# A change to a kernel

A Trainium2 kernel in raw Bass. Each change is traced through the code before it is run; then its result is given, and at the end why.

## The inputs

From the reference program:

~~~python
kernel_name = 'mk_seq_preln_d2_jaxref_r4_515e0a'
~~~

The reference program's inputs, by name, type and shape:

~~~text
L0_attn_x: float32 [4, 1024, 256]
L0_attn_W_in: float32 [256, 1024]
L0_attn_W_A: float32 [512, 16]
L0_attn_W_B: float32 [512, 16]
L0_attn_W_C: float32 [512, 16]
L0_attn_W_out: float32 [512, 256]
L0_attn_norm_w: float32 [512]
L0_ffn_gate_w: float32 [8, 256]
L0_ffn_gate_b: float32 [8]
L0_ffn_w1: float32 [8, 256, 512]
L0_ffn_b1: float32 [8, 512]
L0_ffn_w2: float32 [8, 512, 256]
L0_ffn_b2: float32 [8, 256]
L1_attn_W_qkv: float32 [768, 256]
L1_attn_W_o: float32 [256, 256]
L1_ffn_Wr: float32 [256, 16]
L1_ffn_Wg: float32 [16, 256, 128]
L1_ffn_Wu: float32 [16, 256, 128]
L1_ffn_Wd: float32 [16, 128, 256]
L1_ffn_Sg: float32 [256, 256]
L1_ffn_Su: float32 [256, 256]
L1_ffn_Sd: float32 [256, 256]
~~~

## The kernel

This version passes the check below. Parts that the changes do not touch are left out, as marked.

~~~python
import concourse.bass as bass
from concourse import mybir
from contextlib import ExitStack
FP32 = mybir.dt.float32
FP32R = mybir.dt.float32r
BF16 = mybir.dt.bfloat16
U32 = mybir.dt.uint32
ALU = mybir.AluOpType
ACT = mybir.ActivationFunctionType
AXX = mybir.AxisListType.X
P = 128
H = P // 2
BATCH, SEQ, DM = 4, 1024, 256
TOK = BATCH * SEQ
NT = TOK // P
TPB = SEQ // P
KD = DM // P
LN_EPS = 1e-5
DI, NS = 512, 16
KI = DI // P
NH, HD = 16, 16
RMS_EPS = 1.1920929e-07
class Chain:
    def __init__(self, eng, sem, per_tile):
        self.eng, self.sem, self.per, self.k, self.base = eng, sem, per_tile, 0, 0
    def at(self, t):
        assert self.k in (0, self.per), (self.k, self.per)
        self.base, self.k = t * self.per, 0
    def step(self, ins):
        ins.then_inc(self.sem, 1)
        self.k += 1
        return ins
    def wait(self):
        self.eng.wait_ge(self.sem, self.base + self.k)
    def link(self, ins):
        self.step(ins)
        self.wait()
# ... lines 38 to 42 left out
def wait(eng, sem, value):
    if not isinstance(value, int) or value > 0:
        eng.wait_ge(sem, value)
# ... lines 46 to 49 left out
def interleaved(eng, tiles, steps, unroll=2):
    lags = max(lag for lag, _ in steps)
    first = -(-(lags + 2) // unroll) * unroll
    def at(tau):
        for lag, step in steps:
            if 0 <= tau - lag < tiles:
                step(tau - lag, (tau - lag) // unroll, (tau - lag) % unroll)
# ... lines 57 to 67 left out
    c["ident"] = ident = sb("ident", [P, P])
    c["one"] = one = sb("one", [P, 1])
# ... lines 70 to 109 left out
CAP = TOK + P
G = 2
NG = NT // G
def front(nc, sb, pb, sem, c, x_in, w_in_dram, w_abc_dram, w_out_dram, norm_w_dram, x1_dram, w_gate_dram, gate_b_dram,
          gathered, kept, E, fetch):
    ident, mhalf, one, neg_one, causal4 = c["ident"], c["mhalf"], c["one"], c["neg_one"], c["causal4"]
# ... lines 116 to 119 left out
    n_list = 2 * NT + E - 1
    prob_all, tile_list = kept["prob"], kept["tiles"]
    best_all, pos_f_all, moved = kept["best_at"], kept["pos_f"], kept["moved"]
# ... lines 123 to 128 left out
    x_t = sb("x_t", [P, 3, B4, DM])
# ... lines 130 to 132 left out
    rstd = sb("rstd", [P, B4])
    xn = sb("xn", [P, B4, DM])
    xnt = sb("xnt", [P, 2, KD, P])
# ... lines 136 to 169 left out
    total = sb("total", [P, B4])
    inv = sb("inv", [P, B4])
    best = sb("best", [P, B4, 8])
    best_at = sb("best_at", [P, B4, 8], U32)
# ... lines 174 to 179 left out
    pos_f = sb("pos_f", [P, B4, 2])
    pos = sb("pos", [P, 2, B4, 2], U32)
    experts = kept["experts"]
    zeros = sb("zeros", [P, DM])
    earlier = sb("earlier", [P, P], BF16)
    all_ones = sb("all_ones", [P, P], BF16)
    region = sb("region", [P, E])
    count = sb("count", [P, E])
    count_i = sb("count_i", [P, E], U32)
    n_tiles = sb("n_tiles", [P, E])
    one_e = sb("one_e", [P, E])
    end = sb("end", [P, E])
# ... lines 192 to 198 left out
    ps_y = pb("ps_y", [P, KI, P])
# ... lines 200 to 209 left out
    w_in_loaded, w_abc_loaded, w_out_loaded, w_gate_loaded, w_steps, zeroed, set_up = (sem("p_" + n) for n in (
        "w_in_loaded", "w_abc_loaded", "w_out_loaded", "w_gate_loaded", "w_steps", "zeroed", "set_up"))
    x_loaded = [sem(f"p_x_loaded{s}") for s in range(3)]
# ... lines 213 to 229 left out
    scattered = c["moved"]["r0_scattered"]
# ... lines 231 to 238 left out
    def live(ch):
        return 0 <= ch < C
    with nc.Block() as block:
        @block.sync
        def _(sp):
            def load(ch):
                wait(sp, x1_ready, B4 * (ch - 2))
                sp.dma_start(x_t[:, ch % 3], chunk(x_in, ch)).then_inc(x_loaded[ch % 3], 16)
            def store(ch):
                sp.wait_ge(x1_ready, B4 * (ch + 1))
                sp.dma_start(chunk(x1_dram, ch), x1[:, ch % 2]).then_inc(x1_stored[ch % 2], 16)
# ... lines 250 to 283 left out
            def gate(k, b):
                n = B4 * k + b
                pool.wait_ge(gated_ready, n + 1)
                pool.wait_ge(sig_ready, 2 * n + 2)
                nc.gpsimd.tensor_tensor(xi[:, k % 2, b, :], xi[:, k % 2, b, :], sig_z[:, n % 2, :],
                                        ALU.mult).then_inc(xi_ready, 1)
# ... lines 290 to 369 left out
            def gate(k, b):
                n = B4 * k + b
                dve.wait_ge(sig_ready, 2 * n + 1)
                wait(dve, st_done, k - 1)
                nc.vector.tensor_tensor(xi[:, k % 2, b, :], ps_h[0][:], sig_a[:, n % 2, :], ALU.mult).then_inc(gated_ready, 1)
# ... lines 375 to 704 left out
        def _(pe):
# ... lines 706 to 932 left out
            pe.wait_ge(entry_ready, 2)
            for i in range(2):
# ... lines 935 to 941 stand in the diff
    blocks, w_down, b_down = down
# ... lines 943 to 953 stand in the diff
    ps_x = pb(name + "ps_x", [P, KD, P])
    ps_h = [pb(f"{name}ps_h{s}", [P, width]) for s in range(2)]
    ps_ht = [pb(f"{name}ps_ht{s}", [P, blocks, P]) for s in range(2)]
    ps_y = [pb(f"{name}ps_y{s}", [P, DM]) for s in range(2)]
    x_loaded = [sem(f"{name}x_loaded{s}") for s in range(RING)]
    stored = [sem(f"{name}stored{s}") for s in range(RING)]
    xt_done, xt_ready, h_done, sig_ready, gated, h_ready, ht_done, ht_ready, y_done, y_ready = (sem(name + n) for n in (
# ... lines 961 to 966 left out
    def live(t):
        return 0 <= t < n_list
    with nc.Block() as block:
        @block.sync
        def _(sp):
            row = {}
            def load(t):
# ... lines 974 to 982 stand in the diff
            def look_up(t):
                expert.update(enumerate(entries(pe, t, 0, E - 1), t))
            def turn_x(t):
                pe.wait_ge(x_loaded[t % RING], 16 * (t // RING) + 16)
# ... lines 987 to 990 left out
            def go_up(t):
                pe.wait_ge(xt_ready, t + 1)
                wait(pe, h_ready, t - 1)
                for j in range(KD):
                    last = nc.tensor.matmul(ps_h[t % 2][:], xt[:, t % 2, j, :], w_up[:, j, bass.ts(expert[t], width)],
                                            start=(j == 0), stop=(j == KD - 1))
                last.then_inc(h_done, 1)
# ... lines 998 to 1003 left out
            def go_down(t):
                pe.wait_ge(ht_ready, t + 1)
                wait(pe, y_ready, t - 1)
                for j in range(blocks):
                    last = nc.tensor.matmul(ps_y[t % 2][:], ht[:, t % 2, j, :], w_down[:, j, bass.ts(expert[t], DM)],
                                            start=(j == 0), stop=(j == blocks - 1))
                last.then_inc(y_done, 1)
# ... lines 1011 to 1024 left out
        def _(dve):
            expert = {}
            def hide(t):
# ... lines 1028 to 1031 left out
                if relu:
                    nc.vector.tensor_tensor(h[:, t % 2, :], ps_h[t % 2][:], b_up[:, bass.ts(expert[t], width)], ALU.add).then_inc(h_ready, 1)
                else:
                    dve.wait_ge(sig_ready, t + 1)
                    nc.vector.tensor_tensor(act_g[:, t % 2, :], ps_h[t % 2][:, 0:hidden], sig[:, t % 2, :], ALU.mult).then_inc(gated, 1)
                    dve.wait_ge(gated, t + 1)
                    nc.vector.tensor_tensor(h[:, t % 2, :], ps_h[t % 2][:, hidden:2 * hidden], act_g[:, t % 2, :], ALU.mult).then_inc(h_ready, 1)
            def finish(t):
                dve.wait_ge(y_done, t + 1)
                wait(dve, stored[t % RING], 16 * (t // RING))
                if b_down is not None:
                    nc.vector.tensor_tensor(y[:, t % RING, :], ps_y[t % 2][:], b_down[:, bass.ts(expert[t], DM)], ALU.add).then_inc(y_ready, 1)
                else:
                    nc.vector.tensor_copy(y[:, t % RING, :], ps_y[t % 2][:]).then_inc(y_ready, 1)
            dve.wait_ge(*weights)
            for i in range(n_list + 3):
                late(dve, i)
                if live(i - 1):
                    hide(i - 1)
                if live(i - 3):
                    finish(i - 3)
        @block.scalar
        def _(act):
            def copy_x(t):
                act.wait_ge(xt_done, t + 1)
                wait(act, h_done, t - 1)
                nc.scalar.activation(xt[:, t % 2], ps_x[:], ACT.Copy).then_inc(xt_ready, 1)
            def sigmoid(t):
                act.wait_ge(h_done, t + 1)
                wait(act, gated, t - 1)
                nc.scalar.activation(sig[:, t % 2, :], ps_h[t % 2][:, 0:hidden], ACT.Sigmoid).then_inc(sig_ready, 1)
            def copy_h(t):
                act.wait_ge(ht_done, t + 1)
                wait(act, y_done, t - 1)
                nc.scalar.activation(ht[:, t % 2], ps_ht[t % 2][:], ACT.Relu if relu else ACT.Copy).then_inc(ht_ready, 1)
            def store(t):
                act.wait_ge(y_ready, t + 1)
                act.dma_start(outputs[t * P:(t + 1) * P, :], y[:, t % RING, :]).then_inc(stored[t % RING], 16)
            for i in range(n_list + 4):
                if live(i):
                    copy_x(i)
                if not relu and live(i - 1):
# ... lines 1074 to 1083 stand in the diff
    TG = J * P
    groups = NT // J
    QK = 2 * DM
# ... lines 1087 to 1092 left out
    turn = sb("d_turn", [P, 2, SEQ])
    x_t = sb("d_x", [P, 2, J, DM])
    ye = sb("d_ye", [P, 2, J, 2, DM])
# ... lines 1096 to 1100 left out
    rstd = sb("d_rstd", [P, J])
    bias = sb("d_bias", [P, J])
    xn = sb("d_xn", [P, J, DM])
    xnt = sb("d_xnt", [P, KD, TG])
# ... lines 1105 to 1109 left out
    ps_xnt = pb("d_ps_xnt", [P, KD, TG])
# ... lines 1111 to 1119 left out
    x_loaded = [sem(f"d_x_loaded{s}") for s in range(2)]
    gathered = c["moved"]["d_gathered"]
# ... lines 1122 to 1126 left out
    def turned(g, n, part):
        first = part * QK + n // 2 * DM
        return qkt_dram[first:first + DM, bass.ts(g, TG)].rearrange("(h e i) t -> e h i t", e=2, i=HI)[n % 2]
    def live(g):
        return 0 <= g < groups
    with nc.Block() as block:
        @block.sync
        def _(sp):
            def load(g):
                wait(sp, x2_ready, J * (g - 1))
                sp.dma_start(x_t[:, g % 2], rows(x_dram, g)).then_inc(x_loaded[g % 2], 16)
# ... lines 1138 to 1165 left out
        def _(pool):
            def gather(g, tiles):
                wait(pool, x2_ready, J * (g - 1))
                for j in tiles:
                    for i in range(2):
                        nc.gpsimd.indirect_dma_start(
                            out=ye[:, g % 2, j, i, :], out_offset=None, in_=outputs[:, :],
                            in_offset=bass.IndirectOffsetOnAxis(ap=kept["pos"][:, J * g + j, i:i + 1], axis=0)).then_inc(gathered[g % 2], 16)
# ... lines 1174 to 1352 left out
QW = 2 * P
# ... lines 1354 to 1362 left out
def attention(nc, sb, pb, sem, c, q_first, k_first, first_loaded, qkt_dram, v_dram, heads_dram, inv_dram, fetch):
    ident = c["ident"]
    pairs = BATCH * PAIRS
    NC = TPB
    VR = HD + 1
    KS = 4 * HD
    STC = 4 * P
    area = sum((NC - kc) * P for kc in range(NC))
    NST = area // STC
# ... lines 1372 to 1387 left out
    HALF = NC // 2
# ... lines 1389 to 1397 left out
    region = {(kc, h): (max(kc, HALF * h) * P, (HALF * (h + 1) - max(kc, HALF * h)) * P)
              for kc in range(NC) for h in range(kc // HALF, 2)}
    order = [[(0, 0)], [(0, 1)], [(1, 1)], [(2, 1)], [(3, 1)], [(4, 1)], [(1, 0), (3, 0)], [(2, 0), (6, 1)], [(5, 1), (7, 1)]]
    chunks, place, diagonals = [], {}, []
# ... lines 1402 to 1431 left out
    filled, set_up = sem("t_filled"), sem("t_set_up")
    qk_loaded = [first_loaded] + [sem(f"t_qk_loaded{s}") for s in range(1, RINGQ)]
    row_loaded = [sem(f"t_row_loaded{s}") for s in range(RINGQ)]
    stored = [sem(f"t_stored{s}") for s in range(2)]
# ... lines 1436 to 1450 left out
    def live(p):
        return 0 <= p < pairs
    with nc.Block() as block:
        @block.sync
        def _(sp):
            def load(p):
                wait(sp, st_done, NX * (p - RINGQ) + NX)
                load_heads(sp, p, qs[p % RINGQ], ks[p % RINGQ], qkt_dram, qk_loaded[p % RINGQ])
# ... lines 1459 to 1468 left out
            def store(p):
                sp.wait_ge(att_ready, p + 1)
                sp.dma_start(heads_dram[p], att[:, p % 2, :]).then_inc(stored[p % 2], 16)
# ... lines 1472 to 1535 left out
        def _(dve):
            nc.vector.memset(row_max[:], 0.0).then_inc(filled, 1)
            nc.vector.memset(ks[0][KS:P].bitcast(FP32), 1.0).then_inc(filled, 1)
            nc.vector.memset(ps_o[:], 0.0).then_inc(filled, 1)
            dve.wait_ge(set_up, 1)
            for p in range(pairs):
                wait(dve, maxt_done, p - 1)
                for x, (head, qc, k0, keys) in enumerate(row_pieces[p % 2]):
                    dve.wait_ge(s_done, NP * p + x + 1)
                    at = head * NC + qc
                    final = k0 + keys == (qc + 1) * P
                    if k0:
                        dve.wait_ge(piece_ready, NP * p + x - 1)
                    floor = first_max[:, p % 2, at:at + 1] if k0 else -3.0e38
                    to = (row_max if final else first_max)[:, p % 2, at:at + 1]
                    masks = later[:, STC + P - keys:] if final else later[:, 0:keys]
                    nc.vector.tensor_tensor_reduce(out=seen[:, (NP * p + x) % (RS + 1), 0:keys], in0=bank_of(p, x)[:, 0:keys], in1=masks, scale=1.0,
                                                   scalar=floor, op0=ALU.add, op1=ALU.max, accum_out=to).then_inc(piece_ready, 1)
            dve.wait_ge(sums_loaded, 16 * (BATCH - 1))
            nc.vector.reciprocal(sums, sums).then_inc(inv_ready, 1)
        @block.scalar
        def _(act):
# ... lines 1558 to 1562 left out
            def exponentials(p, i):
# ... lines 1564 to 1566 left out
                base = (i % NST) * STC
                nc.scalar.activation(probs[:, p % 2, i // NST, base:base + STC], ps_st[(NX * p + i) % RT][:], ACT.Exp,
                                     scale=HD ** -0.5).then_inc(exp_ready, 1)
# ... lines 1570 to 1586 left out
        def _(pe):
# ... lines 1588 to 1618 left out
            def average(p, r):
# ... lines 1620 to 1622 left out
                steps = [lane[r] for lane in lanes]
# ... lines 1624 to 1627 left out
                for g, (head, kc, q0, width, col) in enumerate(steps):
                    _, at, first = place[kc, q0 // STC]
# ... lines 1630 to 1640 left out
            for step in range(LAST):
# ... lines 1642 to 1651 left out
                        piece(p, x)
                if j in avg_at and live(q - 1):
# ... lines 1654 to 1659 stand in the diff
    return inv_dram[b * PAIRS:(b + 1) * PAIRS].rearrange("p w (c q) -> (p w c) q", q=P)
def back(nc, sb, pb, sem, c, E, heads_dram, inv_dram, res_dram, gathered, w_o_dram, w_gate_dram, total, xnt,
# ... lines 1662 to 1668 stand in the diff
    w_gate = sb("k_w_gate", [P, KD, E])
    sums = sb("k_sums", [P, P])
    inv = sb("k_inv", [P, P])
# ... lines 1672 to 1674 left out
    res = sb("k_res", [P, R, G, DM])
    stats = sb("k_stats", [P, G, 6])
    mean_var = sb("k_mean_var", [P, 2, G, 2])
# ... lines 1678 to 1684 stand in the diff
    both = sb("k_both", [P, G + 1, E], BF16)
    free_row = sb("k_free_row", [P, E])
    row = sb("k_row", [P, G, E])
# ... lines 1688 to 1694 stand in the diff
    count = sb("k_count", [P, E])
    count_i = sb("k_count_i", [P, E], U32)
    n_tiles = sb("k_n_tiles", [P, E])
    one_e = sb("k_one_e", [P, E])
    end = sb("k_end", [P, E])
# ... lines 1700 to 1706 left out
    ps_xnt = [pb(f"k_ps_xnt{s}", [P, KD, G * P]) for s in range(2)]
# ... lines 1708 to 1712 left out
    (w_o_loaded, w_loaded, sums_loaded, inv_ready, inv_stored, set_up, scaled_ready, wo_done, x_ready, ln_steps, var_ready,
     rstd_ready, bias_ready, xn_ready, xt_done, xt_ready, logits_done,
     logits_taken, best_ready, top_steps, both_ready, rank_done, row_ready, place_steps, pos_ready, shifted_ready,
     exp_ready, list_steps, entry_ready, list_done, list_ready, padded) = (sem("n_" + n) for n in (
        "w_o_loaded", "w_loaded", "sums_loaded", "inv_ready", "inv_stored", "set_up", "scaled_ready", "wo_done", "x_ready",
        "ln_steps", "var_ready", "rstd_ready", "bias_ready", "xn_ready", "xt_done", "xt_ready", "logits_done", "logits_taken", "best_ready", "top_steps", "both_ready", "rank_done",
        "row_ready", "place_steps", "pos_ready", "shifted_ready", "exp_ready", "list_steps", "entry_ready", "list_done",
# ... lines 1720 to 1725 stand in the diff
        @block.sync
        def _(sp):
            def load(g):
                s, batch, w = g % R, g // 4, g % 4
                if g == NG - 4:
                    sp.wait_ge(inv_stored, 16)
                wait(sp, x_ready, g - R + 1)
                pairs = slice(batch * PAIRS, (batch + 1) * PAIRS)
                for kd, part in ((0, 3 - w), (1, w)):
                    cols = slice(kd * QW, (kd + 1) * QW)
                    sp.dma_start(headst[:, s, kd, :], heads_dram[pairs, part * 32:part * 32 + HD, cols]).then_inc(x_loaded[s], 16)
                    sp.dma_start(inv_t[:, s, kd, :], inv_dram[pairs, part:part + 1, cols]
                                 .broadcast_to([PAIRS, HD, QW])).then_inc(x_loaded[s], 16)
                sp.dma_start(res[:, s], res_dram[g * G * P:(g + 1) * G * P, :].rearrange("(j p) n -> p j n", p=P)).then_inc(x_loaded[s], 16)
# ... lines 1740 to 1743 left out
            for g in range(3, NG):
                if g == 7:
# ... lines 1746 to 1752 stand in the diff
            for e0 in range(0, E, 4):
                rows = nc.values_load_multi_w_load_instructions(
                    pad_row[0:1, e0:e0 + 4], engines=[sp.engine], min_val=0, max_val=(E - 1) * CAP + TOK,
                    skip_runtime_bounds_check_because="a row is a region's start and a count of at most all tokens")[1]
                for at in rows:
                    sp.dma_start(gathered[bass.ds(at, P), :], zeros[:]).then_inc(padded, 16)
            sp.wait_ge(padded, 32 * E)
        @block.gpsimd
        def _(pool):
            for tile, value in ((zeros, 0.0), (one_e, 1.0), (earlier, 1.0), (all_ones, 1.0), (both, 0.0)):
                nc.gpsimd.memset(tile[:], value).then_inc(set_up, 1)
            for tile, step, n in ((experts, 1, E), (free_row, CAP, E), (region, CAP, E)):
                nc.gpsimd.iota(tile[:], pattern=[[step, n]], base=0, channel_multiplier=0,
# ... lines 1766 to 1772 stand in the diff
                pool.wait_ge(var_ready, g + 1)
                wait(pool, xn_ready, G * (g - 1))
                nc.gpsimd.tensor_tensor(rstd[:, g % 2], var_eps[:, g % 2], mhalf[:, 0:G], ALU.pow).then_inc(rstd_ready, 1)
# ... lines 1776 to 1785 stand in the diff
                if live(tick):
                    rsqrt(tick)
                if live(tick - 3):
                    scatter(tick - 3, 1)
            for s in range(X):
                pool.wait_ge(scattered[s], 32 * G * len(range(s, NG, X)))
        @block.vector
        def _(dve):
# ... lines 1794 to 1799 left out
            def scale(g):
# ... lines 1801 to 1841 left out
            def place(g):
# ... lines 1843 to 1849 left out
                place_chain.link(nc.vector.tensor_tensor(hot_row[:], hot[:], row[:].unsqueeze(2).broadcast_to([P, G, 2, E]), ALU.mult))
                place_chain.link(nc.vector.reduce_sum(pos_f_all[:, g * G:(g + 1) * G, :], hot_row[:], AXX))
# ... lines 1852 to 1858 stand in the diff
                    measure(tick)
                if live(tick - 2):
# ... lines 1861 to 1867 left out
                if tick == NG + 1:
                    nc.vector.tensor_tensor(soft[:], logits[:], best[:, :, 0:1].broadcast_to([P, NT, E]), ALU.subtract).then_inc(shifted_ready, 1)
# ... lines 1870 to 1876 stand in the diff
            chain.link(nc.vector.tensor_tensor(count[:], free_row[:], region[:], ALU.subtract))
            chain.link(nc.vector.tensor_scalar(count_i[:], count[:], float(P - 1), None, ALU.add))
# ... lines 1879 to 1883 left out
            chain.link(nc.vector.tensor_tensor(passed[:, 1], passed[:, 0], room[:], ALU.mult))
            chain.link(nc.vector.reduce_sum(sums_of[:], passed[:], AXX))
# ... lines 1886 to 1893 stand in the diff
        @block.scalar
        def _(act):
            for kd in range(KD):
                act.dma_start(w_o[:, kd, :], w_o_dram.rearrange("(u e) n -> u e n", e=2 * HD)[:, kd * HD:(kd + 1) * HD, :]).then_inc(w_o_loaded, 16)
            act.dma_start(w_gate[:], w_gate_dram.rearrange("(k p) n -> p k n", p=P)).then_inc(w_loaded, 16)
            def normalise(g):
                act.wait_ge(bias_ready, g + 1)
# ... lines 1901 to 1908 stand in the diff
            for g in range(NG):
                if g == 2:
                    fetch(act)
                normalise(g)
                copy_x(g)
            act.wait_ge(shifted_ready, 2)
            nc.scalar.activation(soft[:], soft[:], ACT.Exp).then_inc(exp_ready, 1)
            nc.scalar.activation(soft_best[:], soft_best[:], ACT.Exp).then_inc(exp_ready, 1)
            act.wait_ge(exp_ready, 2)
        @block.tensor
        def _(pe):
# ... lines 1920 to 1927 left out
            def turn_x(g):
                wait(pe, xt_ready, g - 1)
# ... lines 1930 to 1936 stand in the diff
                wait(pe, logits_taken, g)
                for j in range(G):
# ... lines 1939 to 1963 left out
            for i in range(2):
                last = nc.tensor.matmul(ps_list[0:1, i, :], entry[:, i:i + 1], ident[:], start=True, stop=True)
# ... lines 1966 to 1975 stand in the diff
    ht = sb("f_ht", [P, 2, FB, G * P])
# ... lines 1977 to 2069 stand in the diff
    H0, F1 = w1.shape[2], w_d.shape[1]
    flat = lambda a: a.rearrange("b t m -> (b t) m")
    def scratch(name, shape):
        return nc.dram_tensor(name, shape, FP32).ap()
# ... lines 2074 to 2084 left out
        sb = lambda n, s, d=FP32: own.enter_context(nc.sbuf_tensor(name + n, s, d))
        return {"E": E, "pos": sb("pos_all", [P, NT, 2], U32), "prob": sb("prob_all", [P, NT, 2]),
                "tiles": sb("tile_list", [1, 2, 2 * NT + E - 1], U32), "best_at": sb("best_all", [P, NT, 2]),
                "pos_f": sb("pos_f_all", [P, NT, 2]), "moved": sb("moved", [P, E]), "shift": sb("shift", [P, NT, 2]),
                "experts": sb("experts", [P, E])}
    x1_dram, x2_dram, v_dram = (scratch(n, [TOK, DM]) for n in ("x1_dram", "x2_dram", "v_dram"))
# ... lines 2091 to 2098 stand in the diff
        moe0_loaded, moe1_loaded, first_loaded = sem("moe0_loaded"), sem("moe1_loaded"), sem("t_qk_loaded0")
        ahead = ExitStack()
        x_in = flat(x)
        with ExitStack() as first:
            early = lambda n, s, d=FP32: first.enter_context(nc.sbuf_tensor(n, s, d))
            c = constants(nc, keep, early, sem)
            c["moved"] = {n: [sem(f"{n}{s}") for s in range(2)] for n in ("r0_scattered", "d_gathered", "r1_scattered", "f_gathered")}
            kept = router_keep(first, "r0_", E0)
            with ExitStack() as weights:
                wsb = lambda n, s, d=FP32: weights.enter_context(nc.sbuf_tensor(n, s, d))
# ... lines 2109 to 2118 left out
        with nc.Block() as block:
            @block.gpsimd
            def _(pool):
                pool.sem_clear(range(min(used), max(used) + 1))
        wsb = lambda n, s, d=FP32: whole.enter_context(nc.sbuf_tensor(n, s, d))
        wgu_sb = wsb("wgu_sb", [P, KD, E1 * 2 * F1])
        phase(attention, c, q_first, k_first, first_loaded, qkt_dram, v_dram, headst_dram, inv_dram,
              lambda eng: load_moe1_up(eng, moe1_loaded, wgu_sb, w_gu))
        ahead.close()
# ... lines 2128 to 2142 stand in the diff
    here, picks = kept["here"][:], kept["best_at"][:].rearrange("p t i -> p (t i)")
    if i == 5:
        steps.at(0)
        steps.step(nc.vector.tensor_tensor(here, kept["experts"][:].unsqueeze(1).broadcast_to([P, 2 * NT, E]),
                                           picks.unsqueeze(2).broadcast_to([P, 2 * NT, E]), ALU.is_equal))
    if i == 7:
        steps.wait()
        steps.step(nc.vector.tensor_tensor(here, here, kept["moved"][:].unsqueeze(1).broadcast_to([P, 2 * NT, E]), ALU.mult))
    if i == 9:
        steps.wait()
        steps.step(nc.vector.reduce_sum(kept["shift"][:].rearrange("p t i -> p (t i)"), here, AXX))
    if i == 11:
# ... lines 2155 to 2167 stand in the diff
    for j in range(KD):
        eng.dma_start(w1_sb[:, j, :].rearrange("p (e h) -> p e h", h=H0),
                     w1[:, j * P:(j + 1) * P, :].rearrange("e p h -> p e h")).then_inc(loaded, 16)
    for j in range(H0 // P):
        eng.dma_start(w2_sb[:, j, :].rearrange("p (e h) -> p e h", h=DM),
                     w2[:, j * P:(j + 1) * P, :].rearrange("e p h -> p e h")).then_inc(loaded, 16)
    for dst, src in ((b1_sb, b1), (b2_sb, b2)):
        eng.dma_start(dst[:], src.rearrange("e h -> (e h)").partition_broadcast(P)).then_inc(loaded, 16)
    return 16 * (KD + H0 // P + 2)
def load_shared(eng, weights, sg, su, sd):
    w_up, w_down, loaded = weights
    FS = sg.shape[1]
    eng.dma_start(w_up[:, :, 0:FS], sg.rearrange("(k p) n -> p k n", p=P)).then_inc(loaded, 16)
# ... lines 2181 to 2216 left out
    for i, (shape, dtype) in enumerate(_OUTS):
# ... lines 2218 to 2221 left out
~~~

## The check

Each version is built for the chip and then run in the instruction-level simulator with its race detector on. The run must end, and the outputs must be finite and agree with the reference within bounds. A version can fail by a data race, a semaphore race, a deadlock, NaN or inf, wrong values, a read of memory that it has not written, or a refusal by the build. The simulator fills memory that was never written with NaN and refuses most reads of bytes that still belong to an earlier tile. The race detector takes semaphore waits and drains, with what follows from them, as order. Queue order serves between TensorE's matmuls and transposes, except in the row-tile case below; on another engine it does not order a compute instruction's write after an earlier compute instruction's read, whatever the distance. It also counts as data races, when nothing orders them, two engines on one PSUM bank and 32-partition quadrant, reads included; two matmuls from different row tiles of one tiling mode into one bank and quadrant; and two Pool instructions in which different Q7 cores both read or both write the same 16 partitions, the cores being counted from each operand's start partition. A wait on an engine's compute instruction covers its earlier compute instructions. Most reads of SBUF or PSUM bytes last written under another tensor's name are refused, padding included.

## Change 1, to the kernel above

~~~diff
--- before.py
+++ after.py
@@ -935,7 +935,7 @@
                 last = nc.tensor.matmul(ps_list[0:1, i, :], entry[:, i:i + 1], ident[:], start=True, stop=True)
             last.then_inc(list_done, 1)
 RING = 6
-def run_experts(nc, sb, pb, sem, c, name, E, gathered, outputs, kept, up, down, weights, late):
+def run_experts(nc, sb, pb, sem, c, name, E, gathered, outputs, kept, up, down, weights, late, by_row=False):
     ident = c["ident"]
     n_list = 2 * NT + E - 1
     width, w_up, b_up = up
@@ -943,11 +943,14 @@
     hidden = blocks * P
     relu = b_up is not None
     tiles = kept["tiles"]
-    x_t = sb(name + "x_t", [P, RING, DM])
+    x_t = sb(name + "x_t", [P, RING, gathered.shape[1]])
     xt = sb(name + "xt", [P, 2, KD, P])
     h = sb(name + "h", [P, 2, hidden])
     ht = sb(name + "ht", [P, 2, blocks, P])
     y = sb(name + "y", [P, RING, DM])
+    if by_row:
+        place, spare = sb(name + "place", [P, n_list], U32), sb(name + "spare", [P, n_list])
+        place_taken, spare_ready = sem(name + "place_taken"), sem(name + "spare_ready")
     if not relu:
         sig = sb(name + "sig", [P, 2, hidden])
         act_g = sb(name + "act_g", [P, 2, hidden])
@@ -974,9 +977,32 @@
                 if t % 4 == 0:
                     row.update(enumerate(entries(sp, t, 1, E * CAP + (E - 1) * P), t))
                 wait(sp, xt_done, t - RING + 1)
+                if by_row:
+                    wait(sp, place_taken, t - RING + 1)
                 sp.dma_start(x_t[:, t % RING, :], gathered[bass.ds(row[t], P), :]).then_inc(x_loaded[t % RING], 16)
             for t in range(n_list):
                 load(t)
+        if by_row:
+            @block.gpsimd
+            def _(pool):
+                def take_place(t):
+                    pool.wait_ge(x_loaded[t % RING], 16 * (t // RING) + 16)
+                    nc.gpsimd.tensor_tensor(place[:, t:t + 1], x_t[:, t % RING, DM:DM + 1], spare[:, t:t + 1], ALU.min).then_inc(place_taken, 1)
+                def send(t):
+                    pool.wait_ge(place_taken, t + 1)
+                    pool.wait_ge(y_ready, t + 1)
+                    nc.gpsimd.indirect_dma_start(out=outputs[:, :], out_offset=bass.IndirectOffsetOnAxis(ap=place[:, t:t + 1], axis=0),
+                                                 in_=y[:, t % RING, :], in_offset=None).then_inc(stored[t % RING], 16)
+                nc.gpsimd.iota(spare[:], pattern=[[P, n_list]], base=2 * TOK, channel_multiplier=1,
+                               allow_small_or_imprecise_dtypes=True).then_inc(spare_ready, 1)
+                pool.wait_ge(spare_ready, 1)
+                for i in range(n_list + 3):
+                    if live(i):
+                        take_place(i)
+                    if live(i - 3):
+                        send(i - 3)
+                for s in range(RING):
+                    pool.wait_ge(stored[s], 16 * len(range(s, n_list, RING)))
         @block.tensor
         def _(pe):
             expert = {}
@@ -1074,10 +1100,11 @@
                     sigmoid(i - 1)
                 if live(i - 2):
                     copy_h(i - 2)
-                if live(i - 4):
+                if not by_row and live(i - 4):
                     store(i - 4)
-            for s in range(RING):
-                act.wait_ge(stored[s], 16 * len(range(s, n_list, RING)))
+            if not by_row:
+                for s in range(RING):
+                    act.wait_ge(stored[s], 16 * len(range(s, n_list, RING)))
 def project_qkv(nc, sb, pb, sem, c, x_dram, outputs, kept, sum_dram, w_qkv_dram, rope_dram, qkt_dram, v_dram, fetch):
     ident, mhalf = c["ident"], c["mhalf"]
     J = 4
@@ -1654,6 +1681,7 @@
                     for r in avg_at[j]:
                         average(q - 1, r)
 FS = 256
+SHARED_BACK = 0
 def sums_of_batch(heads_dram, b):
     return heads_dram[b * PAIRS:(b + 1) * PAIRS].rearrange("p (w r) (c q) -> (p w) r c q", r=32, q=P)[:, HD]
 def inverse_of_batch(inv_dram, b):
@@ -1662,7 +1690,7 @@
          kept, fetch):
     ident, mhalf = c["ident"], c["mhalf"]
     tile_list, best, soft, soft_best = kept["tiles"], kept["best"], kept["soft"], kept["soft_best"]
-    best_all, pos_f_all, moved = kept["best_at"], kept["pos_f"], kept["moved"]
+    best_all, pos_f_all = kept["best_at"], kept["pos_f"]
     n_list = 2 * NT + E - 1
     R, X = 3, 5
     w_o = sb("k_w_o", [P, KD, DM])
@@ -1678,7 +1706,8 @@
     var_eps = sb("k_var_eps", [P, 2, G])
     rstd = sb("k_rstd", [P, 2, G])
     bias = sb("k_bias", [P, 2, G])
-    xn = sb("k_xn", [P, X, G, DM])
+    xn = sb("k_xn", [P, X, G, 2, DM + 1])
+    token = sb("k_token", [P, NT, 2])
     logits = sb("k_logits", [P, NT, E])
     best_at = sb("k_best_at", [P, G, 8], U32)
     hot = sb("k_hot", [P, G, 2, E])
@@ -1688,7 +1717,7 @@
     hot_row = sb("k_hot_row", [P, G, 2, E])
     pos = sb("k_pos", [P, NT, 2], U32)
     experts = kept["experts"]
-    zeros = sb("k_zeros", [P, DM])
+    zeros = sb("k_zeros", [P, DM + 1])
     earlier = sb("k_earlier", [P, P], BF16)
     all_ones = sb("k_all_ones", [P, P], BF16)
     region = sb("k_region", [P, E])
@@ -1720,6 +1749,7 @@
         "list_ready", "padded"))
     x_loaded = [sem(f"n_x_loaded{s}") for s in range(R)]
     scattered = [sem(f"n_scattered{s}") for s in range(X)]
+    places_written, spare_written = sem("n_places_written"), sem("n_spare_written")
     def live(g):
         return 0 <= g < NG
     with nc.Block() as block:
@@ -1746,7 +1776,8 @@
                     sp.wait_ge(inv_ready, 1)
                     sp.dma_start(inverse_of_batch(inv_dram, BATCH - 1), inv[:]).then_inc(inv_stored, 16)
                 load(g)
-            sp.wait_ge(set_up, 10)
+            sp.wait_ge(set_up, 11)
+            sp.wait_ge(spare_written, 1)
             for e in range(E):
                 sp.dma_start(gathered[E * CAP + e * P:E * CAP + (e + 1) * P, :], zeros[:]).then_inc(padded, 16)
             sp.wait_ge(list_ready, 1)
@@ -1766,7 +1797,10 @@
                                allow_small_or_imprecise_dtypes=True).then_inc(set_up, 1)
             nc.gpsimd.iota(place_no[:], pattern=[[0, 1]], base=0, channel_multiplier=1,
                            allow_small_or_imprecise_dtypes=True).then_inc(set_up, 1)
-            pool.wait_ge(set_up, 9)
+            nc.gpsimd.iota(token[:], pattern=[[P, NT], [TOK, 2]], base=0, channel_multiplier=1,
+                           allow_small_or_imprecise_dtypes=True).then_inc(set_up, 1)
+            pool.wait_ge(set_up, 10)
+            nc.gpsimd.memset(zeros[:, DM:DM + 1], float(4 * TOK)).then_inc(spare_written, 1)
             nc.gpsimd.affine_select(out=earlier[:], in_=earlier[:], compare_op=ALU.is_gt, fill=0.0, base=0,
                                     pattern=[[1, P]], channel_multiplier=-1).then_inc(set_up, 1)
             def rsqrt(g):
@@ -1776,10 +1810,11 @@
             def scatter(g, j):
                 if j == 0:
                     pool.wait_ge(pos_ready, g + 1)
+                    pool.wait_ge(places_written, g + 1)
                 for i in range(2):
                     nc.gpsimd.indirect_dma_start(
                         out=gathered[:, :], out_offset=bass.IndirectOffsetOnAxis(ap=pos[:, g * G + j, i:i + 1], axis=0),
-                        in_=xn[:, g % X, j, :], in_offset=None).then_inc(scattered[g % X], 16)
+                        in_=xn[:, g % X, j, i, :], in_offset=None).then_inc(scattered[g % X], 16)
             for tick in range(NG + 3):
                 if live(tick - 3):
                     scatter(tick - 3, 0)
@@ -1852,7 +1887,7 @@
                 nc.vector.tensor_copy(pos[:, g * G:(g + 1) * G, :], pos_f_all[:, g * G:(g + 1) * G, :]).then_inc(pos_ready, 1)
             scale(0)
             scale(1)
-            dve.wait_ge(set_up, 10)
+            dve.wait_ge(set_up, 11)
             for tick in range(NG + 2):
                 if live(tick):
                     add_res(tick)
@@ -1870,7 +1905,7 @@
                     nc.vector.tensor_tensor(soft_best[:], best[:, :, 0:2], best[:, :, 0:1].broadcast_to([P, NT, 2]), ALU.subtract).then_inc(shifted_ready, 1)
                 if live(tick - 2):
                     place(tick - 2)
-            chain = Chain(dve, list_steps, 11)
+            chain = Chain(dve, list_steps, 9)
             chain.at(0)
             dve.wait_ge(row_ready, 2 * NG)
             nc.vector.tensor_copy(pad_row[:], free_row[0:1, :]).then_inc(list_ready, 1)
@@ -1886,8 +1921,6 @@
             nc.vector.tensor_scalar(entry[:, 0:1], sums_of[:, 0:1], float(E - 1), None, ALU.min).then_inc(entry_ready, 1)
             nc.vector.scalar_tensor_tensor(out=entry[:, 1:2], in0=place_no[:], scalar=float(P), in1=sums_of[:, 1:2], op0=ALU.mult,
                                            op1=ALU.add).then_inc(entry_ready, 1)
-            chain.link(nc.vector.tensor_tensor(moved[:], end[:], n_tiles[:], ALU.subtract))
-            chain.link(nc.vector.scalar_tensor_tensor(out=moved[:], in0=moved[:], scalar=float(P), in1=region[:], op0=ALU.mult, op1=ALU.subtract))
             dve.wait_ge(list_done, 1)
             nc.vector.tensor_copy(tile_list[:], ps_list[0:1, :, 0:n_list]).then_inc(list_ready, 1)
             dve.wait_ge(list_ready, 2)
@@ -1901,8 +1934,11 @@
                 if g >= X:
                     act.wait_ge(scattered[g % X], 32 * G * (g // X))
                 for j in range(G):
-                    nc.scalar.activation(xn[:, g % X, j, :], total[:, g * G + j, :], ACT.Identity, bias=bias[:, g % 2, j:j + 1],
-                                         scale=rstd[:, g % 2, j:j + 1]).then_inc(xn_ready, 1)
+                    nc.scalar.activation(xn[:, g % X, j, :, 0:DM], total[:, g * G + j, :].unsqueeze(1).broadcast_to([P, 2, DM]), ACT.Identity,
+                                         bias=bias[:, g % 2, j:j + 1], scale=rstd[:, g % 2, j:j + 1]).then_inc(xn_ready, 1)
+                if g == 0:
+                    act.wait_ge(set_up, 11)
+                nc.scalar.activation(xn[:, g % X, :, :, DM], token[:, g * G:(g + 1) * G, :], ACT.Copy).then_inc(places_written, 1)
             def copy_x(g):
                 act.wait_ge(xt_done, g + 1)
                 nc.scalar.activation(xnt[:, :, g * G * P:(g + 1) * G * P], ps_xnt[g % 2][:], ACT.Copy).then_inc(xt_ready, 1)
@@ -1930,7 +1966,7 @@
                 for j in range(G):
                     pe.wait_ge(xn_ready, G * g + j + 1)
                     for kd in range(KD):
-                        last = nc.tensor.transpose(ps_xnt[g % 2][:, kd, j * P:(j + 1) * P], xn[:, g % X, j, kd * P:(kd + 1) * P], ident[:])
+                        last = nc.tensor.transpose(ps_xnt[g % 2][:, kd, j * P:(j + 1) * P], xn[:, g % X, j, 0, kd * P:(kd + 1) * P], ident[:])
                 last.then_inc(xt_done, 1)
             def weigh(g):
                 pe.wait_ge(xt_ready, g + 1)
@@ -1966,10 +2002,9 @@
             last.then_inc(list_done, 1)
 def finish(nc, sb, pb, sem, c, outputs, kept, total, xnt, weights, out_dram):
     w_up, w_down, w_loaded = weights
-    FS = w_up.shape[2] // 2
     FB = FS // P
-    R = 3
-    ye = sb("f_ye", [P, R, G, 2, DM])
+    R = 4
+    ye = sb("f_ye", [P, R, 2, G, DM])
     y = sb("f_y", [P, 2, G, DM])
     sig = sb("f_sig", [P, 2, FB, G * P])
     act_g = sb("f_act_g", [P, 2, FB, G * P])
@@ -1977,93 +2012,111 @@
     ps_g = [pb(f"f_ps_g{s}", [P, FB, G * P]) for s in range(2)]
     ps_u = [pb(f"f_ps_u{s}", [P, FB, G * P]) for s in range(2)]
     ps_y = [pb(f"f_ps_y{s}", [P, G, DM]) for s in range(2)]
-    g_done, u_done, y_done, sig_ready, gated, h_ready, one_added, two_added, y_ready = (sem("f_" + n) for n in (
-        "g_done", "u_done", "y_done", "sig_ready", "gated", "h_ready", "one_added", "two_added", "y_ready"))
-    gathered = [sem(f"f_came{s}") for s in range(R)]
+    g_done, u_done, y_done, sig_ready, gated, h_ready, one_added, two_added, summed = (sem("f_" + n) for n in (
+        "g_done", "u_done", "y_done", "sig_ready", "gated", "h_ready", "one_added", "two_added", "summed"))
+    loaded = [sem(f"f_loaded{s}") for s in range(R)]
     stored = [sem(f"f_stored{s}") for s in range(2)]
-    def live(g):
-        return 0 <= g < NG
+    NS = NG - SHARED_BACK
+    order = []
+    for k in range(NS + 1):
+        order += [k] if k < SHARED_BACK else []
+        order += [SHARED_BACK + k - 1] if k else []
+    turn = {g: q for q, g in enumerate(order)}
+    def live(k):
+        return 0 <= k < NS
     with nc.Block() as block:
-        @block.gpsimd
-        def _(pool):
-            for g in range(NG):
-                wait(pool, two_added, G * (g - R + 1))
-                for j in range(G):
-                    for i in range(2):
-                        nc.gpsimd.indirect_dma_start(
-                            out=ye[:, g % R, j, i, :], out_offset=None, in_=outputs[:, :],
-                            in_offset=bass.IndirectOffsetOnAxis(ap=kept["pos"][:, g * G + j, i:i + 1], axis=0)).then_inc(gathered[g % R], 16)
         @block.vector
         def _(dve):
-            def gate(g):
-                dve.wait_ge(sig_ready, g + 1)
-                nc.vector.tensor_tensor(act_g[:, g % 2], ps_g[g % 2][:], sig[:, g % 2], ALU.mult).then_inc(gated, 1)
-                dve.wait_ge(gated, g + 1)
-                dve.wait_ge(u_done, g + 1)
-                wait(dve, y_done, g - 1)
-                nc.vector.tensor_tensor(ht[:, g % 2], ps_u[g % 2][:], act_g[:, g % 2], ALU.mult).then_inc(h_ready, 1)
-            def combine(g):
-                dve.wait_ge(gathered[g % R], 32 * G * (g // R) + 32 * G)
+            def gate(k):
+                dve.wait_ge(sig_ready, k + 1)
+                nc.vector.tensor_tensor(act_g[:, k % 2], ps_g[k % 2][:], sig[:, k % 2], ALU.mult).then_inc(gated, 1)
+                dve.wait_ge(gated, k + 1)
+                dve.wait_ge(u_done, k + 1)
+                wait(dve, y_done, k - 1)
+                nc.vector.tensor_tensor(ht[:, k % 2], ps_u[k % 2][:], act_g[:, k % 2], ALU.mult).then_inc(h_ready, 1)
+            def add_up(g):
+                q = turn[g]
+                shared = g >= SHARED_BACK
+                dve.wait_ge(loaded[q % R], 32 * (q // R) + 32)
                 for j in range(G):
                     t = g * G + j
-                    nc.vector.scalar_tensor_tensor(out=total[:, t, :], in0=ye[:, g % R, j, 0, :], scalar=kept["prob"][:, t, 0:1],
+                    nc.vector.scalar_tensor_tensor(out=total[:, t, :], in0=ye[:, q % R, 0, j, :], scalar=kept["prob"][:, t, 0:1],
                                                    in1=total[:, t, :], op0=ALU.mult, op1=ALU.add).then_inc(one_added, 1)
+                wait(dve, stored[q % 2], 16 * (q // 2))
                 for j in range(G):
                     t = g * G + j
-                    dve.wait_ge(one_added, t + 1)
-                    nc.vector.scalar_tensor_tensor(out=total[:, t, :], in0=ye[:, g % R, j, 1, :], scalar=kept["prob"][:, t, 1:2],
-                                                   in1=total[:, t, :], op0=ALU.mult, op1=ALU.add).then_inc(two_added, 1)
-                dve.wait_ge(two_added, G * g + G)
-                dve.wait_ge(y_done, g + 1)
-                wait(dve, stored[g % 2], 16 * (g // 2))
-                nc.vector.tensor_tensor(y[:, g % 2], total[:, g * G:(g + 1) * G, :], ps_y[g % 2][:], ALU.add).then_inc(y_ready, 1)
-            for tick in range(NG + 1):
-                if live(tick):
-                    gate(tick)
-                if live(tick - 1):
-                    combine(tick - 1)
+                    dve.wait_ge(one_added, G * q + j + 1)
+                    nc.vector.scalar_tensor_tensor(out=total[:, t, :] if shared else y[:, q % 2, j, :], in0=ye[:, q % R, 1, j, :],
+                                                   scalar=kept["prob"][:, t, 1:2], in1=total[:, t, :], op0=ALU.mult, op1=ALU.add).then_inc(two_added, 1)
+                if shared:
+                    k = g - SHARED_BACK
+                    dve.wait_ge(two_added, G * q + G)
+                    dve.wait_ge(y_done, k + 1)
+                    nc.vector.tensor_tensor(y[:, q % 2], total[:, g * G:(g + 1) * G, :], ps_y[k % 2][:], ALU.add).then_inc(summed, 1)
+            for k in range(NS + 1):
+                if live(k):
+                    gate(k)
+                if k < SHARED_BACK:
+                    add_up(k)
+                if live(k - 1):
+                    add_up(SHARED_BACK + k - 1)
         @block.scalar
         def _(act):
-            for g in range(NG):
-                act.wait_ge(g_done, g + 1)
-                wait(act, gated, g - 1)
-                nc.scalar.activation(sig[:, g % 2], ps_g[g % 2][:], ACT.Sigmoid).then_inc(sig_ready, 1)
+            for k in range(NS):
+                act.wait_ge(g_done, k + 1)
+                wait(act, gated, k - 1)
+                nc.scalar.activation(sig[:, k % 2], ps_g[k % 2][:], ACT.Sigmoid).then_inc(sig_ready, 1)
         @block.sync
         def _(sp):
-            for g in range(NG):
-                sp.wait_ge(y_ready, g + 1)
-                sp.dma_start(out_dram[g * G * P:(g + 1) * G * P, :].rearrange("(j p) n -> p j n", p=P), y[:, g % 2]).then_inc(stored[g % 2], 16)
+            def load(q):
+                wait(sp, two_added, G * (q - R + 1))
+                for i in range(2):
+                    first = i * TOK + order[q] * G * P
+                    sp.dma_start(ye[:, q % R, i], outputs[first:first + G * P, :].rearrange("(j p) n -> p j n", p=P)).then_inc(loaded[q % R], 16)
+            def store(q):
+                g = order[q]
+                sp.wait_ge(two_added, G * q + G)
+                if g >= SHARED_BACK:
+                    sp.wait_ge(summed, g - SHARED_BACK + 1)
+                sp.dma_start(out_dram[g * G * P:(g + 1) * G * P, :].rearrange("(j p) n -> p j n", p=P), y[:, q % 2]).then_inc(stored[q % 2], 16)
+            for q in range(R):
+                load(q)
+            for q in range(NG):
+                if q + R < NG:
+                    load(q + R)
+                store(q)
             for s in range(2):
                 sp.wait_ge(stored[s], 16 * (NG // 2))
         @block.tensor
         def _(pe):
-            def go_up(g):
+            def go_up(k):
+                cols = slice((SHARED_BACK + k) * G * P, (SHARED_BACK + k + 1) * G * P)
                 for f in range(FB):
                     for kd in range(KD):
-                        last = nc.tensor.matmul(ps_g[g % 2][:, f, :], w_up[:, kd, f * P:(f + 1) * P],
-                                                xnt[:, kd, g * G * P:(g + 1) * G * P], start=(kd == 0), stop=(kd == KD - 1))
+                        last = nc.tensor.matmul(ps_g[k % 2][:, f, :], w_up[:, kd, f * P:(f + 1) * P],
+                                                xnt[:, kd, cols], start=(kd == 0), stop=(kd == KD - 1))
                 last.then_inc(g_done, 1)
-                wait(pe, h_ready, g - 1)
+                wait(pe, h_ready, k - 1)
                 for f in range(FB):
                     for kd in range(KD):
-                        last = nc.tensor.matmul(ps_u[g % 2][:, f, :], w_up[:, kd, FS + f * P:FS + (f + 1) * P],
-                                                xnt[:, kd, g * G * P:(g + 1) * G * P], start=(kd == 0), stop=(kd == KD - 1))
+                        last = nc.tensor.matmul(ps_u[k % 2][:, f, :], w_up[:, kd, FS + f * P:FS + (f + 1) * P],
+                                                xnt[:, kd, cols], start=(kd == 0), stop=(kd == KD - 1))
                 last.then_inc(u_done, 1)
-            def go_down(g):
-                pe.wait_ge(h_ready, g + 1)
-                wait(pe, y_ready, g - 1)
+            def go_down(k):
+                pe.wait_ge(h_ready, k + 1)
+                wait(pe, summed, k - 1)
                 for j in range(G):
                     for f in range(FB):
-                        last = nc.tensor.matmul(ps_y[g % 2][:, j, :], ht[:, g % 2, f, j * P:(j + 1) * P], w_down[:, f, :],
+                        last = nc.tensor.matmul(ps_y[k % 2][:, j, :], ht[:, k % 2, f, j * P:(j + 1) * P], w_down[:, f, :],
                                                 start=(f == 0), stop=(f == FB - 1))
                 last.then_inc(y_done, 1)
             pe.wait_ge(w_loaded, 48)
-            for tick in range(NG + 1):
-                if live(tick):
-                    wait(pe, gated, tick - 1)
-                    go_up(tick)
-                if live(tick - 1):
-                    go_down(tick - 1)
+            for k in range(NS + 1):
+                if live(k):
+                    wait(pe, gated, k - 1)
+                    go_up(k)
+                if live(k - 1):
+                    go_down(k - 1)
 def build(nc, x, w_in, w_abc, w_out, norm_w, gate_w, gate_b, w1, b1, w2, b2, w_qkv, w_o, rope, w_route, w_gu, w_d,
           sg, su, sd, out):
     E0, E1 = gate_w.shape[1], w_route.shape[1]
@@ -2091,8 +2144,8 @@
     headst_dram = scratch("headst_dram", [BATCH * PAIRS, P, 2 * QW])
     inv_dram = scratch("inv_dram", [BATCH * PAIRS, 4, 2 * QW])
     qkt_dram = scratch("qkt_dram", [4 * DM, TOK])
-    gathered = [scratch(f"gathered{i}_dram", [E * (CAP + P), DM]) for i, E in enumerate((E0, E1))]
-    outputs = [scratch(f"outputs{i}_dram", [(2 * NT + E - 1) * P, DM]) for i, E in enumerate((E0, E1))]
+    gathered = [scratch("gathered0_dram", [E0 * (CAP + P), DM]), scratch("gathered1_dram", [E1 * (CAP + P), DM + 1])]
+    outputs = [scratch("outputs0_dram", [(2 * NT + E0 - 1) * P, DM]), scratch("outputs1_dram", [2 * TOK + (2 * NT + E1 - 1) * P, DM])]
     with ExitStack() as whole:
         keep = lambda n, s, d=FP32: whole.enter_context(nc.sbuf_tensor(n, s, d))
         sem = lambda n: whole.enter_context(nc.semaphore(n))
@@ -2128,15 +2181,14 @@
         wd_sb = wsb("wd_sb", [P, F1 // P, E1 * DM])
         kept = router_keep(whole, "r1_", E1)
         kept.update(best=wsb("r1_best", [P, NT, 8]), soft=wsb("r1_soft", [P, NT, E1]), soft_best=wsb("r1_soft_best", [P, NT, 2]),
-                    sum=wsb("r1_soft_sum", [P, NT]), inv=wsb("r1_soft_inv", [P, NT]), here=wsb("r1_here", [P, 2 * NT, E1]),
-                    steps=Chain(nc.vector, sem("r1_settled"), 8))
+                    sum=wsb("r1_soft_sum", [P, NT]), inv=wsb("r1_soft_inv", [P, NT]), steps=Chain(nc.vector, sem("r1_settled"), 3))
         total = wsb("whole_sum", [P, NT, DM])
         xnt_all = wsb("xnt_all", [P, KD, TOK])
         shared = wsb("w_shared_up", [P, KD, 2 * sg.shape[1]]), wsb("w_shared_down", [P, sg.shape[1] // P, DM]), sem("shared_loaded")
         phase(back, c, E1, headst_dram, inv_dram, x2_dram, gathered[1], w_o, w_route, total, xnt_all, kept,
               lambda eng: (load_moe1_down(eng, moe1_loaded, wd_sb, w_d), load_shared(eng, shared, sg, su, sd)))
         phase(run_experts, c, "m1_", E1, gathered[1], outputs[1], kept, (2 * F1, wgu_sb, None), (F1 // P, wd_sb, None),
-              (moe1_loaded, 16 * (KD + 1)), lambda dve, i: settle(dve, nc, kept, i))
+              (moe1_loaded, 16 * (KD + 1)), lambda dve, i: weights_of_choice(dve, nc, kept, i), by_row=True)
         phase(finish, c, outputs[1], kept, total, xnt_all, shared, flat(out))
 def settle(dve, nc, kept, i):
     steps, E = kept["steps"], kept["E"]
@@ -2155,13 +2207,18 @@
         steps.wait()
         steps.link(nc.vector.tensor_tensor(kept["shift"][:], kept["shift"][:], kept["pos_f"][:], ALU.add))
         steps.step(nc.vector.tensor_copy(kept["pos"][:], kept["shift"][:]))
-    if i == 13 and "soft" in kept:
+    if i == 13:
+        steps.wait()
+def weights_of_choice(dve, nc, kept, i):
+    steps = kept["steps"]
+    if i == 5:
+        steps.at(0)
         steps.step(nc.vector.reduce_sum(kept["sum"][:], kept["soft"][:], AXX))
-    if i == 15 and "soft" in kept:
+    if i == 7:
         steps.wait()
         steps.link(nc.vector.reciprocal(kept["inv"][:], kept["sum"][:]))
         steps.step(nc.vector.tensor_tensor(kept["prob"][:], kept["soft_best"][:], kept["inv"][:].unsqueeze(2).broadcast_to([P, NT, 2]), ALU.mult))
-    if i == 17:
+    if i == 9:
         steps.wait()
 def load_moe0(eng, loaded, w1_sb, w1, w2_sb, w2, b1_sb, b1, b2_sb, b2):
     H0 = w1.shape[2]
~~~

### Trace

1. Hunks in order.
   - `run_experts` gains `by_row`, a wider `x_t`, the tiles `place` and `spare`, and the semaphores `place_taken` and `spare_ready`.
   - SP's load gains a wait, and a Pool program (`take_place`, `send`) replaces ACT's stores.
   - `back` gets `xn` as [P,5,2,2,257], `token`, `zeros` 257 wide, `places_written` and `spare_written`. `set_up` goes from 10 to 11, and the two `moved` steps are dropped.
   - `finish` reads `outputs` by plain DMA in a ring of 4, with `loaded`, `summed` and `order`.
   - `build` changes the DRAM shapes. `settle` is split and `weights_of_choice` is new.

2. `set_up`. The printed increments are 5 memsets, 3 iotas, `place_no`, `token` (10 in all) and `affine_select` (11). Pool waits for 10, so the memset of `zeros[:, DM:DM+1]` follows the whole-tile memset. SP waits for 11 and for `spare_written` before it reads `zeros`. ACT waits for 11 before the first read of `token`, and DVE also waits for 11. All increments come from Pool before its tick loop, so ACT's new wait in `normalise(0)` closes no cycle. PE's opening lines are left out.

3. `token` is p + 128t + 4096i, the row of token and choice; its largest value, 8191, is exact in fp32. ACT writes `xn[..., 0:DM]` from a source broadcast over the two copies, then column DM from `token`. Both are fp32 SBUF operands with matching shapes, [P,2,256] and [P,2,2]. Transposes and scatters together read copies 0 and 1, columns 0 to 256, and every one of these is written.

4. Can `xn` slots be overwritten early? Each g posts 2·2·16 = 64 on `scattered[g % X]`, and ACT waits `32 * G * (g // X)`: 64 at g=5, 192 at g=15. PE's reads of slot g-5 precede `xt_done`, which ACT waits for in `copy_x`. Scatter waits `places_written, g + 1`, which follows both activations of that g on ACT. The slot is covered in both directions.

5. The list chain loses its last two links, and `Chain(dve, list_steps, 9)` matches. The per-tile count is asserted only at `at`, called once with k=0. `moved` in this router is then read by nobody, as `settle` is no longer its `late`. The waits that went with the links guarded only `moved` itself; the entry writes are followed by `entry_ready`.

6. `take_place` and `send`. Load t=6 waits `xt_done` 1 and `place_taken` 1 before refilling slot 0; the last load waits n_list-6. `take_place(t)` waits `x_loaded` 16·(t//6)+16. Each t owns a `place` column, so nothing there is reused. `send(t)` waits `place_taken, t + 1` and `y_ready, t + 1`. DVE's `finish(t)` waits `stored[t % RING]` at 16·(t//6), now posted by Pool's DMA, before reusing `y`. The closing waits moved to Pool with their counts unchanged. `spare` is waited on through `spare_ready`. The min takes fp32 inputs from SBUF, writes U32, and starts every operand at partition 0, so each Q7 core keeps its own partitions.

7. Deadlock? Pool at i does `take_place(i)` and then `send(i-3)`. Load i needs at most `place_taken` i-5, already past. `finish(i-3)` needs `stored` of t=i-9, which Pool issued earlier. The loop advances.

8. Destination rows. Real rows get 0..8191, each exactly once. A pad row carries 16384 and gets min(16384, 8192 + 128t + p). For t=0 that is 8192+p; for t=63 it is 16256+p. For t=64 the spare is 16384+p, so every pad row becomes 16384. Are these in bounds? `outputs[1]` has 8192 + 128·n_list rows, and n_list is 64+E-1, so 16384 exists once E is at least 2.

9. Does that clamp hurt? Tiles from 64 on can send many pad rows to row 16384, and neighbouring sends have no wait between them: `send(69)` does not wait for `send(68)`. The Trainium skill's DMA page says two DMAs through the same engine are not ordered without a wait on the first one's completion semaphore, and that indices repeated within one indirect DMA leave one writer's data. Pad inputs are zeros and this call has `b_down` None, so each such write carries 0.0. `finish` reads rows `i * TOK + ...` only up to 8191, so the values cannot change. Whether the detector compares the runtime rows of indirect writes is not shown. A rule charging the whole tensor would already object to the unordered scatters into `gathered[:, :]`. The overlap stays open as a possible race.

10. Unwritten bytes. Tails of regions and unused tiles are filled from `zeros`, now 257 wide like `gathered[1]`, so column DM is written before SP loads it. Rows 0..8191 of `outputs` are all written, and Pool waits every `stored` before its program ends.

11. `weights_of_choice`: at i=5 sum (count 1), at 7 wait 1, reciprocal linked (2), product (3), at 9 wait 3. `Chain(..., 3)` agrees. `prob` is ready before `finish`. In `settle`, the final wait moves to i=13, after the copy at i=11.

12. `finish` with `SHARED_BACK` 0: `NS` is 16 and `order` is 0..15. Load 4 waits `two_added` 2, which means both tiles of q=0 were consumed; load 15 waits 24, the end of q=11. DVE waits `loaded[q % 4]` 32·(q//4)+32, two DMAs of 16 each. `one_added` 2q+j+1 orders the second accumulation, `two_added` 2q+2 the final sum. `y` slot q%2 is guarded by `stored` 16·(q//2), and the store waits `summed` q+1. PE's `go_down(k)` waits `summed` k-1, so `ps_y[k % 2]` has been read. SP at q=0 does load(4), then store(0); DVE needs only loads 0 to 3 by then. At q=15 only the store remains.

13. DVE's reuse of `act_g` at k: `sig_ready` k+1 follows PE's `go_up(k)`, issued after `go_down(k-2)` waited `h_ready` k-1. The order holds. `FS` 256 gives FB 2, one 2 KiB bank per PSUM tile.

14. Space grows by about 10 KiB for `xn` and 4 KiB for `ye`; the total cannot be formed. Whether `phase` forwards the keyword `by_row` is left out.

15. Weighing. All printed waits and counts close. The riskiest access is the set of pad-row writes to row 16384, harmless in value because `finish` stops at row 8191, but unordered and so a possible data race. A pass is forecast by a modest margin, with that race the main alternative.

Verdict before the run: it passes the check (chance of passing: 60 in 100).

### Result

The version was refused by the build.

~~~text
AssertionError: tensor_tensor on nc.gpsimd: an integer min needs in0, in1 and out of one dtype, got dt.float32, dt.float32 and dt.uint32 (neuron-cc: NCC_EBIR028 "Integer TensorTensor operation min requires matching dtypes for all operands"); convert first, or use nc.vector.tensor_tensor
  line 2134, in phase: build_it(nc, lambda n, s, d=FP32: own.enter_context(nc.sbuf_tensor(n, s, d)),
  line 986, in run_experts: @block.gpsimd
  line 1001, in _: take_place(i)
  line 990, in take_place: nc.gpsimd.tensor_tensor(place[:, t:t + 1], x_t[:, t % RING, DM:DM + 1], spare[:, t:t + 1], ALU.min).then_inc(place_taken, 1)
~~~

## Trying a fix

The build refuses `nc.gpsimd.tensor_tensor` in `take_place`, first reached through line 1001, because its `min` mixes dtypes: `x_t` and `spare` are float32, while `place`, added by the change with `U32`, is the output. Step 6 noted the mix but passed it. A repair needs a float32 `min` and a separate conversion, because `send` needs integer offsets. `spare` can take the result in place, as column t has no other use; the copy then needs a wait on the `min`. Pool keeps both, so SP's and `send`'s waits on `place_taken` still serve. The other printed Pool `tensor_tensor` calls use float32. The same `min` has a second slip: `4 * TOK` is 16384, equal to the first spare of t=64, so later tiles repeat one row. `8 * TOK` exceeds every spare.

~~~diff
--- before.py
+++ after.py
@@ -988,5 +988,7 @@
                 def take_place(t):
                     pool.wait_ge(x_loaded[t % RING], 16 * (t // RING) + 16)
-                    nc.gpsimd.tensor_tensor(place[:, t:t + 1], x_t[:, t % RING, DM:DM + 1], spare[:, t:t + 1], ALU.min).then_inc(place_taken, 1)
+                    nc.gpsimd.tensor_tensor(spare[:, t:t + 1], x_t[:, t % RING, DM:DM + 1], spare[:, t:t + 1], ALU.min).then_inc(spare_ready, 1)
+                    pool.wait_ge(spare_ready, t + 2)
+                    nc.gpsimd.tensor_copy(place[:, t:t + 1], spare[:, t:t + 1]).then_inc(place_taken, 1)
                 def send(t):
                     pool.wait_ge(place_taken, t + 1)
@@ -1801,5 +1803,5 @@
                            allow_small_or_imprecise_dtypes=True).then_inc(set_up, 1)
             pool.wait_ge(set_up, 10)
-            nc.gpsimd.memset(zeros[:, DM:DM + 1], float(4 * TOK)).then_inc(spare_written, 1)
+            nc.gpsimd.memset(zeros[:, DM:DM + 1], float(8 * TOK)).then_inc(spare_written, 1)
             nc.gpsimd.affine_select(out=earlier[:], in_=earlier[:], compare_op=ALU.is_gt, fill=0.0, base=0,
                                     pattern=[[1, P]], channel_multiplier=-1).then_inc(set_up, 1)
~~~

All `min` operands are now float32, and the copy converts exact whole numbers. `spare_ready` is 1 after the iota and t+2 after the `min` of t, so the copy follows it; `place_taken` still rises once per tile and covers the read of `x_t`. The list comes from 128 partitions, so spares stay below 24576, under 32768, and pad rows are distinct. No tile grows. A build rule on Pool's converting copy, or a hidden later fault, remains possible. Chance of passing: 77 in 100.

The patched version was refused by the build.

~~~text
AssertionError: tensor_tensor on nc.gpsimd: min with in0 dt.float32, in1 dt.float32 and out dt.float32 has no Pool-engine datapath: with a floating-point out the Pool engine runs only pow, or add, subtract and mult on floating-point inputs (neuron-cc: NCC_IBIR766 "the Pool engine only supports pow/add/subtract/mult for float TensorTensor", or NCC_IXCG966 / NCC_IXCG083 when in0 is a 32- or 64-bit integer); use nc.vector.tensor_tensor
  line 2136, in phase: build_it(nc, lambda n, s, d=FP32: own.enter_context(nc.sbuf_tensor(n, s, d)),
  line 986, in run_experts: @block.gpsimd
  line 1003, in _: take_place(i)
  line 990, in take_place: nc.gpsimd.tensor_tensor(spare[:, t:t + 1], x_t[:, t % RING, DM:DM + 1], spare[:, t:t + 1], ALU.min).then_inc(spare_ready, 1)
~~~

### A second try, on top of the first

The first patch fell short: the mixed-dtype refusal is gone, and the same call now shows the deeper fault. Its placement on Pool was wrong. In `tensor_tensor` with a floating-point output Pool runs only `pow`, `add`, `subtract` and `mult`, so the float32 `min` at line 990, reached through line 1003, has no datapath, and converting afterwards cannot help. The repair needs another engine, and the message names `nc.vector.tensor_tensor`. On DVE the `min` can write `place` as `U32` directly, as `count_i` is written from float32, so the copy goes. `take_place(i - 1)` belongs just before `hide(i - 1)`. DVE must wait for Pool's iota through `spare_ready` and for `x_loaded`; `place_taken` still releases SP's slot and Pool's `send`. The other printed Pool `tensor_tensor` calls are `mult` and `pow`.

~~~diff
--- before.py
+++ after.py
@@ -986,9 +986,4 @@
             @block.gpsimd
             def _(pool):
-                def take_place(t):
-                    pool.wait_ge(x_loaded[t % RING], 16 * (t // RING) + 16)
-                    nc.gpsimd.tensor_tensor(spare[:, t:t + 1], x_t[:, t % RING, DM:DM + 1], spare[:, t:t + 1], ALU.min).then_inc(spare_ready, 1)
-                    pool.wait_ge(spare_ready, t + 2)
-                    nc.gpsimd.tensor_copy(place[:, t:t + 1], spare[:, t:t + 1]).then_inc(place_taken, 1)
                 def send(t):
                     pool.wait_ge(place_taken, t + 1)
@@ -998,10 +993,6 @@
                 nc.gpsimd.iota(spare[:], pattern=[[P, n_list]], base=2 * TOK, channel_multiplier=1,
                                allow_small_or_imprecise_dtypes=True).then_inc(spare_ready, 1)
-                pool.wait_ge(spare_ready, 1)
-                for i in range(n_list + 3):
-                    if live(i):
-                        take_place(i)
-                    if live(i - 3):
-                        send(i - 3)
+                for t in range(n_list):
+                    send(t)
                 for s in range(RING):
                     pool.wait_ge(stored[s], 16 * len(range(s, n_list, RING)))
@@ -1072,8 +1063,15 @@
                 else:
                     nc.vector.tensor_copy(y[:, t % RING, :], ps_y[t % 2][:]).then_inc(y_ready, 1)
+            def take_place(t):
+                dve.wait_ge(x_loaded[t % RING], 16 * (t // RING) + 16)
+                nc.vector.tensor_tensor(place[:, t:t + 1], x_t[:, t % RING, DM:DM + 1], spare[:, t:t + 1], ALU.min).then_inc(place_taken, 1)
             dve.wait_ge(*weights)
+            if by_row:
+                dve.wait_ge(spare_ready, 1)
             for i in range(n_list + 3):
                 late(dve, i)
                 if live(i - 1):
+                    if by_row:
+                        take_place(i - 1)
                     hide(i - 1)
                 if live(i - 3):
~~~

DVE takes a float32 `min` and writes `U32`, so neither refusal applies. Load t needs `place_taken` t-5, which DVE posts before it needs that load, and `finish(t)` needs only the send of t-6, so no cycle closes. `place_taken` still rises once per tile. Pool keeps only the iota and the sends. The change has not been simulated yet, so a later fault in `finish`, in the scatters or in space may still show. Chance of passing: 77 in 100.

The patched version passed the check.

The run confirms that the check accepts the `min` on DVE; nothing ran on a chip. The patch cures the fault: the `min` no longer stands on Pool. By the printed waits `take_place` could also follow `hide(i - 1)`; that was not run. "The repair needs another engine" says more than the messages do: the first one also offers "convert first", and a `U32` `min` on Pool after both inputs are converted was not tried. No run tested `8 * TOK` alone; its bound on `spare` is likely. That other Pool inputs "use float32" guesses at declarations of `xi`. "needs only the send of t-6" omits `y_done`; "only the iota and the sends" omits Pool's closing waits.

## Why change 1 failed

One build rule refused change 1 and another refused the first try, each shown by its message. In `tensor_tensor` on Pool an integer `min` needs a single dtype throughout, and with a floating-point output `tensor_tensor` there has no `min`, so the first try, which kept the `min` in float32 and converted its result, met the second rule. Both are raised while the program is traced, before any wait counts. Before the change ACT stored `y` at rows fixed by t, and `run_experts` needed neither `place` nor a `min`.

On a chip. The build refuses this version, so no program exists and nothing reaches a chip.

The trace in hindsight. Step 6 went wrong by what it left untested at "The min takes fp32 inputs from SBUF, writes U32, and starts every operand at partition 0". It stated the mismatch and then tested only memory and partitions, assuming that Pool has a `min` for these dtypes. The Trainium skill's GPSIMD page gives one dtype for both inputs and the output as the condition of an exact 32-bit integer add, which was a hint; the rules for `min` come from the messages.

Step 8's arithmetic holds: 16384 caps every pad row from tile 64 on. The patched version writes 32768 as the pad marker. If `n_list` is at most 128, as the list's 128 partitions make likely, the minimum is `spare` itself, 8192 + 128t + p, a separate row for each pad and inside `outputs[1]`. Step 9's repeated writes to row 16384 are then absent. Whether the clamped version would have been reported as a race was not run.

Step 15 ranked that possible race first, though a refusal by the build comes before any run.

To carry over. When a change adds a `tensor_tensor` on `nc.gpsimd`, check its operation against the declared dtypes of both inputs and the output before tracing its waits: an integer `min` needs all three the same, and with a floating-point output Pool runs only `pow`, or `add`, `subtract` and `mult` on floating-point inputs, so a `min` is refused.
